# A change to a kernel

A Trainium2 kernel in raw Bass. Each change is traced through the code before it is run; then its result is given, and at the end why.

## The inputs

From the reference program:

~~~python
kernel_name = 'mk_lm_tower_d1_tok_ids1024_r4_c0cdb6'
~~~

The reference program's inputs, by name, type and shape:

~~~text
x: int32 [4, 1024]
L0_tok_coeff_weight: float32 [50257, 4]
L0_tok_base_embed_weight: float32 [4, 256]
L0_tok_lang_bias: float32 [4, 256]
L0_attn_Wv: float32 [256, 256]
L0_attn_bv: float32 [256]
L0_attn_Wo: float32 [256, 256]
L0_attn_bo: float32 [256]
L0_ffn_moe_router: float32 [256, 8]
L0_ffn_moe_w13: float32 [8, 256, 1024]
L0_ffn_moe_w2: float32 [8, 512, 256]
~~~

## The kernel

This version passes the check below. Parts that the changes do not touch are left out, as marked.

~~~python
import math
from contextlib import ExitStack
import concourse.bass as bass
from concourse import mybir
F32 = mybir.dt.float32
BF16 = mybir.dt.bfloat16
F16 = mybir.dt.float16
I32 = mybir.dt.int32
U32 = mybir.dt.uint32
ALU = mybir.AluOpType
ACT = mybir.ActivationFunctionType
X = mybir.AxisListType.X
ds = bass.ds
P = 128
NBATCH, S, D = 4, 1024, 256
T = NBATCH * S
NT = T // P
KT = S // P
H = 16
DK = D // H
NB = 4
NA = NB + 1
E, FF = 8, 512
PART = 32
NSPLIT = 6
HG = H // 4
XR0 = 64
XC0 = XR0 + NA
XROWS = XC0 + NB
QROWS = XROWS + NA * NA
ONE_PAIR = 0x3F803F80
NJ = D // DK
NR = S // NJ
# ... lines 34 to 40 left out
TROWS = 3 * P
# ... lines 42 to 45 left out
GROUPS = NBATCH * HG
GITEMS = 4 * 2 * KT
GQUADS = GITEMS // 4
ITEMS = GROUPS * GITEMS
# ... lines 50 to 74 left out
class Chain:
    def __init__(self, eng, sem):
        self.eng, self.sem, self.n = eng, sem, 0
    def __call__(self, instruction):
        self.n += 1
        instruction.then_inc(self.sem, 1)
        self.eng.wait_ge(self.sem, self.n)
def attention(g, ins, out, sem, tmp, early, late, initial):
    PS, w13, w2 = g.PS, ins["w13"], ins["w2"]
# ... lines 84 to 87 left out
    m5T, bv_s = early("m5T", [P, 2, NA]), early("bv_s", [P, 2])
    rep, kmov, m5_rows = early("rep", [P, 2, PART]), early("kmov", [P, 2, H, PART]), early("m5_rows", [P, 2, PART])
    k1, k2, kres = early("k1", [PART, H * PART], BF16), early("k2", [PART, H * PART], BF16), early("kres", [PART, H * PART])
    head_i, head_mask, mmask = early("head_i", [P, 2, H], I32), early("head_mask", [P, 2, H]), early("mmask", [P, 2, H, NA])
    mod_i, mod_sel, tri_f = early("mod_i", [P, P], I32), early("mod_sel", [P, P]), early("tri_f", [P, P])
    kn = early("kn", [XC0, NA, H])
    xtok = late("xtok", [P, KT, QROWS])
    ak_one, ak_rep = late("ak_one", [P, KT, PART], BF16), late("ak_rep", [P, KT, 4, PART], BF16)
    quad, a_res = late("quad", [P, KT, NB, NB]), late("a_res", [P, 2, KT, NA])
    tmax, csum, tvar, tseed = late("tmax", [P, KT]), late("csum", [P, KT]), late("tvar", [P, KT]), late("tseed", [P, KT], I32)
    trstd, tt = late("trstd", [P, KT]), late("tt", [P, KT])
    kq = late("kq", [QROWS, H])
    z_c, xa = xtok[:, :, XC0:XROWS], xtok[:, :, XR0:XC0]
# ... lines 101 to 107 left out
    ak_ready, xT_mm, xT_copied = sem("ak_ready"), sem("xT_mm"), sem("xT_copied")
    ak_mm, ak_copied, xq_copied = sem("ak_mm"), sem("ak_copied"), sem("xq_copied")
# ... lines 110 to 116 left out
    qf = tmp("qf", [P, 2, S], BF16)
    bo_wide, m_blk = tmp("bo_wide", [P, 2, H]), tmp("m_blk", [P, 2, 2, 2, NJ, NB])
# ... lines 119 to 122 left out
    z, z_blk = tmp("z", [P, 2, 4, NJ // 2, NB]), tmp("z_blk", [P, 2, 2, P])
# ... lines 124 to 153 left out
    folded, fold_read, rden_step = sem("folded"), sem("fold_read"), sem("rden_step")
    blk_zeroed, z_turned, z_placed = sem("blk_zeroed"), sem("z_turned"), sem("z_placed")
    heads_ready = sem("heads_ready")
    h_mm, h_copied, chosen_ready = sem("h_mm"), sem("h_copied"), sem("chosen_ready")
    rank_mm, rank_read, pos_ready = sem("rank_mm"), sem("rank_read"), sem("pos_ready")
    gap_ready, gap_done, rows_ready = sem("gap_ready"), sem("gap_done"), sem("rows_ready")
    h_stored, x_stored = [sem("h_stored0"), sem("h_stored1")], [sem("x_stored0"), sem("x_stored1")]
    noted, dve_step = [sem("noted0"), sem("noted1")], sem("p_dve_step")
    w_in, w_hi, w_lo = [sem(f"w_in{k}") for k in range(WB)], sem("w_hi"), sem("w_lo")
    wo_in, blank_in, ex_in = sem("wo_in"), sem("blank_in"), sem("ex_in")
    router_mm, router_copied = sem("router_mm"), sem("router_copied")
    blk_ready, pair_mm, pair_copied = sem("blk_ready"), sem("pair_mm"), sem("pair_copied")
    near_ready, near_mm = sem("near_ready"), sem("near_mm")
    row_ready, table_in, table_copied, table_turned = sem("row_ready"), sem("table_in"), sem("table_copied"), sem("table_turned")
    scaled, halved, hot_ready = sem("scaled"), sem("halved"), sem("hot_ready")
    idx_ready, flags_ready, zeroed = sem("idx_ready"), sem("flags_ready"), sem("zeroed")
    ACC, UB = 6, 7
    LAST = GROUPS - 1
    BC, BCT, PROD, M5T, KMOV, MMASK = range(1, 7)
    ZT, TRI, TOT = 256, 288, 288 + 2 * E
    pieces = []
    for e in range(E):
        for c in range(2):
            pieces.append((w13[e, P * c:P * c + P, :], g.w13_p[:, 0, c, e, :], g.w13_p[:, 1, c, e, :]))
    for e in range(E):
        pieces.append((w2[e].rearrange("(c p) d -> p c d", p=P), g.w2_p[:, 0, :, e, :], g.w2_p[:, 1, :, e, :]))
    PAIRS = {(1, 0): 4, (2, 1): 5, (3, 12): 6, (3, 13): 7}
    W13 = 2 * E
    BESIDE = W13 + EARLY
    def raw(n):
        piece = w_raw[:, n % WB, :]
        return piece if n < W13 else piece.rearrange("p (c d) -> p c d", c=4)
    def pieces_of(grp):
        return range(BESIDE * grp // GROUPS, BESIDE * (grp + 1) // GROUPS)
    def unit_items(u):
        return range(WIDE * u, min(WIDE * u + WIDE, ITEMS))
    def place_of(item):
        return item // GITEMS, item % (GITEMS // 2) // 4, item % GITEMS // (GITEMS // 2), item % 4
    def preparing(grp, step):
        batch = grp // HG + 1
        return batch if initial and grp % HG == step and batch < NBATCH else None
    def tile_of(grp, kk):
        return KT * (grp // HG) + 2 * (grp % HG) + kk
    def sync(sp):
        out_rows = out[0:T].rearrange("(t p) d -> p t d", p=P)
        x_rows = g.xrows.rearrange("(t p) d -> p t d", p=P)
        def load(n):
            if n >= WB:
                sp.wait_ge(w_lo, n - WB + 1)
            sp.dma_start(raw(n), pieces[n][0]).then_inc(w_in[n % WB], 16)
        def store_h(grp):
            t = tile_of(grp, 0)
            sp.wait_ge(h_copied, 2 * grp + 2)
            sp.dma_start(out_rows[:, t:t + 2], h1s[:, grp % 2, :, 0:D]).then_inc(h_stored[grp % 2], 16)
# ... lines 208 to 211 left out
        def weights_and_keys():
# ... lines 213 to 225 left out
            for n in range(NA):
                sp.dma_start(kq[XROWS + NA * n:XROWS + NA * n + NA, :],
# ... lines 228 to 230 left out
        def heads_of_batches():
            sp.wait_ge(heads_ready, 1)
            for b in range(1, NBATCH):
                sp.dma_start(g.xT[0:XR0, S * b:S * b + S], g.xT[0:XR0, 0:S]).then_inc(heads_in, 16)
        if initial:
            weights_and_keys()
        for grp in range(GROUPS):
# ... lines 238 to 251 left out
        store_x(GROUPS - 2)
        store_h(GROUPS - 1)
        store_x(GROUPS - 1)
        if initial:
            sp.wait_ge(heads_in, 16 * (NBATCH - 1))
        for k in range(2):
            sp.wait_ge(h_stored[k], 16 * (GROUPS // 2))
            sp.wait_ge(x_stored[k], 16 * (GROUPS // 2))
    def tensor(pe):
        def query_product(grp, half):
            n, b, hg = 2 * grp + half, grp // HG, grp % HG
            if n >= 1:
                pe.wait_ge(u_read, n)
            if initial and half == 0 and grp == 1:
                pe.wait_ge(pair_copied, KT // 2)
            if initial and half == 0 and hg == 0:
                pe.wait_ge(krb_ready, b + 1)
                pe.wait_ge(xq_copied, b + 1)
            if half == 0 and grp >= 2:
                pe.wait_ge(h_copied, 2 * (grp - 2) + 2)
            pe.matmul(PS[:, UB, :], g.krb[:, b % 2, P * hg:P * hg + P],
                      g.xq[:, S * b + 512 * half:S * b + 512 * half + 512], start=True, stop=True).then_inc(u_mm, 1)
        def scores(u):
            if u >= BUFS:
                pe.wait_ge(exp_done, u - BUFS + 1)
            for i, item in enumerate(unit_items(u)):
# ... lines 278 to 280 left out
                if initial and item % (HG * GITEMS) == 0:
                    pe.wait_ge(ak_copied, grp // HG + 1)
                r, k0 = slice(32 * slot, 32 * slot + 32), S * (grp // HG) + P * kt
                last = pe.matmul(PS[:, WIDE * (u % BUFS) + i, :], g.ak[r, k0:k0 + P],
                                 qf[r, grp % 2, 512 * c:512 * c + 512], start=True, stop=True)
            last.then_inc(scores_ready, 1)
        def sums(quad):
# ... lines 288 to 290 left out
            if initial and quad % (HG * GQUADS) == 0:
                pe.wait_ge(va_ready, grp // HG + 1)
            pe.wait_ge(exp_done, (4 * quad + 3) // WIDE + 1)
            for slot in range(4):
                last = pe.matmul(PS[32 * slot:32 * slot + 32, ACC, :], g.va[:, KT * (grp // HG) + kt, c, :],
                                 prob[:, (4 * quad + slot) % (RING * WIDE), :],
                                 start=kt == 0 and c == 0, stop=kt == KT - 1 and c == 1)
            last.then_inc(summed, 1)
        def fold(grp):
            pe.wait_ge(acc_copied, grp + 1)
            pe.wait_ge(u_read, min(2 * grp + 4, 2 * GROUPS))
# ... lines 302 to 307 left out
            batch = preparing(grp, 1)
            if batch is not None:
                pe.wait_ge(xT_copied, 2 * batch + 2)
            batch = preparing(grp, 2)
            if batch is not None:
# ... lines 313 to 323 left out
        def tile_rows(grp, kk):
# ... lines 325 to 329 left out
            if initial and grp == HG:
                pe.wait_ge(heads_in, 16 * (NBATCH - 1))
            if kk == 0:
                pe.wait_ge(z_placed, grp + 1)
            else:
                pe.wait_ge(h_copied, 2 * grp + 1)
            pe.matmul(PS[:, UB, 0:DE], g.xT[0:XROWS, P * t:P * t + P], g.resid[:], start=True, stop=False)
            pe.matmul(PS[:, UB, 0:DE], z_blk[:, grp % 2, kk, :], g.pair[:, t % KT, :], start=False, stop=True).then_inc(h_mm, 1)
        def last_residuals():
            for kk in range(2):
                t = tile_of(LAST, kk)
                pe.matmul(PS[:, kk, 0:DE], g.xT[0:XROWS, P * t:P * t + P], g.resid[:], start=True, stop=False)
        def last_rows():
            pe.wait_ge(z_placed, LAST + 1)
            for kk in range(2):
                t = tile_of(LAST, kk)
                pe.matmul(PS[:, kk, 0:DE], z_blk[:, LAST % 2, kk, :], g.pair[:, t % KT, :], start=False, stop=True).then_inc(h_mm, 1)
        def slot_table():
            pe.wait_ge(hot_ready, 1)
            for k in range(4):
                pe.matmul(PS[:, 0, 0:ECOLS], row_hot[:, k, :], tile_hot[:, k, :], start=k == 0, stop=False)
            pe.wait_ge(table_copied, 1)
            pe.matmul(PS[:, 0, 0:ECOLS], table_f[:], g.ident[:, 0:ECOLS], start=False, stop=True).then_inc(table_turned, 1)
        def rank(grp):
            pe.wait_ge(chosen_ready, grp + 1)
            pe.wait_ge(u_read, min(2 * grp + 6, 2 * GROUPS))
            batch = preparing(grp + 1, 1)
            if batch is not None:
# ... lines 358 to 364 stand in the diff
                pe.wait_ge(pair_copied, KT)
            pick = chosen[:].rearrange("p t e -> p (t e)")
            pe.matmul(PS[:, UB, TRI:TRI + 2 * E], g.tri_b[:], pick, start=True, stop=True)
            pe.matmul(PS[:, UB, TOT:TOT + 2 * E], g.ones_b[:], pick, start=True, stop=True).then_inc(rank_mm, 1)
        def pair_product(k):
            pe.wait_ge(blk_ready, k + 1)
            if k >= 1:
                pe.wait_ge(pair_copied, k)
            if k == 4:
                pe.wait_ge(u_read, 4)
            if k == 5:
                pe.wait_ge(xT_copied, 4)
            if k == 6:
                pe.wait_ge(u_read, 10)
            for c in range(2):
                last = pe.matmul(PS[:, UB, 0:DE], m_blk[:, k % 2, c].rearrange("p h j n -> p (h j n)"),
                                 g.woT_s[:, c, :], start=c == 0, stop=c == 1)
            last.then_inc(pair_mm, 1)
        def router_mean():
            pe.wait_ge(later_in, 64)
            pe.wait_ge(u_read, 2)
            for c in range(2):
                last = pe.matmul(PS[:, UB, 0:E], g.ones[:], g.rt_s[:, c, :], start=c == 0, stop=c == 1)
            last.then_inc(router_mm, 1)
        def router_products():
# ... lines 390 to 411 left out
        def turn_keys(batch, bank):
            pe.wait_ge(ak_ready, batch + 1)
            for t in range(KT):
                last = pe.transpose(PS[:, bank, :].bitcast(BF16)[:, P * t:P * t + P],
                                    ak_rep[:, t].rearrange("p k r -> p (k r)"), g.identb[:])
            last.then_inc(ak_mm, 1)
        def own_scores(batch, bank):
            pe.wait_ge(xT_copied, 2 * batch + 2)
            for c in range(2):
                last = pe.matmul(PS[PART * c:PART * c + H, bank, :], kq[XR0:QROWS, :],
                                 g.xT[XR0:QROWS, S * batch + 512 * c:S * batch + 512 * c + 512], start=True, stop=True)
            last.then_inc(own_mm, 1)
        def weights_and_keys():
# ... lines 425 to 445 left out
            for k in range(2):
                last = pe.matmul(PS[0:PART, 6, :], m5_rows[:, k, :], kmov[:, k].rearrange("p h r -> p (h r)"),
# ... lines 448 to 450 left out
            for k in range(2):
                last = pe.matmul(PS[:, 5, 0:H * NA], mod_sel[:], mmask[:, k].rearrange("p h n -> p (h n)"),
# ... lines 453 to 461 left out
        def after(quad):
# ... lines 463 to 484 left out
            if at in (f + 7, f + 9) and 1 <= grp < GROUPS - 1:
# ... lines 486 to 489 left out
            if at == ready and preparing(grp, 1):
                pe.wait_ge(u_read, 2 * grp + 4)
                turn_tokens(preparing(grp, 1), 0, UB)
            if at == ready and preparing(grp, 2):
                pe.wait_ge(u_read, 2 * grp + 4)
                turn_keys(preparing(grp, 2), UB)
            if at == ready and initial and grp == GROUPS - HG:
# ... lines 497 to 500 left out
            if at == 15 and preparing(grp, 1):
                pe.wait_ge(rank_read, grp)
                turn_tokens(preparing(grp, 1), 1, UB)
            if at == 15 and preparing(grp, 2):
                pe.wait_ge(rank_read, grp)
                own_scores(preparing(grp, 2), UB)
# ... lines 507 to 510 left out
        if initial:
# ... lines 512 to 517 left out
            pe.wait_ge(kq_in, 16 * NA)
# ... lines 519 to 528 left out
        for u in range(UNITS):
            if u + BUFS - 1 < UNITS:
                scores(u + BUFS - 1)
            if waiting is not None:
                after(waiting)
                waiting = None
            while 4 * quad + 3 < WIDE * u and 4 * quad + 3 < ITEMS:
                sums(quad)
                if gap_follows(quad) and quad % GQUADS != GQUADS - 1:
                    waiting = quad
                else:
                    after(quad)
                quad += 1
        if waiting is not None:
            after(waiting)
        while quad < ITEMS // 4:
            sums(quad)
            after(quad)
            quad += 1
        last_residuals()
        fold(LAST)
        turn(LAST)
        last_rows()
        rank(LAST)
        slot_table()
        pe.wait_ge(near_ready, 1)
        pe.matmul(PS[0:1, 5, 0:1], near_p[:], g.ones[:, 0:1], start=True, stop=True).then_inc(near_mm, 1)
        for n in range(12):
            pe.matmul(PS[:, 0, :], g.ones_b[:], g.ak[:, 0:512], start=True, stop=True)
    def gpsimd(pool):
        def low(n):
            pool.wait_ge(w_hi, n + 1)
            pool.tensor_tensor(pieces[n][2], raw(n), pieces[n][1], ALU.subtract).then_inc(w_lo, 1)
        def note(grp):
            pool.wait_ge(pos_ready, grp + (2 if grp < HG else 1))
            for k in range(2):
                for kk in range(2):
                    pool.indirect_dma_start(g.slots, bass.IndirectOffsetOnAxis(
                        pos_i[:, grp % 2, 2 * k + kk:2 * k + kk + 1].bitcast(U32), 0),
                        g.pair_no[:, tile_of(grp, kk), k:k + 1], None,
                        bounds_check=TROWS * P - 1, oob_is_err=True).then_inc(noted[grp % 2], 16)
        def gather(batch):
            for t in range(KT * batch, KT * batch + KT):
                pool.indirect_dma_start(g.cw[:, t, :], None, ins["coeff"],
                                        bass.IndirectOffsetOnAxis(g.xi[:, t:t + 1].bitcast(U32), 0)).then_inc(gathered[batch], 16)
        def values(batch):
            pool.wait_ge(xtok_ready, batch + 1)
# ... lines 576 to 581 stand in the diff
            step(pool.memset(g.xT[0:XR0, 0:S], 0.0))
            step(pool.memset(own_head, 1.0))
            step(pool.affine_select(own_head, own_head, [[1, S]], ALU.is_ge, 0.0, 0, -NR))
            pool.affine_select(own_head, own_head, [[-1, S]], ALU.is_ge, 0.0, NR - 1, NR).then_inc(heads_ready, 1)
            step(pool.memset(g.fold_sel[:], 0.0))
            picks = g.fold_sel[:].rearrange("p (c s r) -> p c s r", c=2, s=4)
            step(pool.affine_select(picks, picks, [[-8, 2], [-32, 4], [-1, 8]], ALU.not_equal, 1.0, 0, 1))
            step(pool.affine_select(tri_f[:], g.ones[:], [[1, P]], ALU.is_gt, 0.0, 0, -1))
            step(pool.tensor_copy(g.tri_b[:], tri_f[:]))
            step(pool.memset(g.ones_b[:], 1.0))
            step(pool.iota(g.iota_i[:], [[1, P]], 0, 0))
            step(pool.tensor_copy(g.iota_r[:], g.iota_i[:]))
            step(pool.iota(g.iota_i[:, 0:E], [[S * NBATCH, E]], 0, 0))
            step(pool.tensor_copy(g.expert_base[:], g.iota_i[:, 0:E]))
            step(pool.iota(g.iota_i[:, 0:ECOLS], [[0, ECOLS // 2], [2 * P, 2]], 2 * T, 2))
            step(pool.tensor_copy(g.spare_row[:], g.iota_i[:, 0:ECOLS]))
            step(pool.iota(g.pair_no[:], [[2 * P, NT], [1, 2]], 0, 2))
            step(pool.memset(g.blank[:], 4 * T))
            pool.sem_inc(consts_ready, 1)
        if initial:
            pool.iota(mod_i[:], [[1, P]], P, -1).then_inc(const_ready, 1)
            pool.iota(head_i[:], [[P, 2], [-DK, H]], 0, 1).then_inc(const_ready, 1)
            pool.iota(g.iota_p[:], [[0, 1]], 0, 1).then_inc(const_ready, 1)
            pool.wait_ge(x_in, 16)
            gather(0)
            gather(1)
            pool.wait_ge(va_zeroed, 1)
            values(0)
            gather(2)
            gather(3)
            constants()
        pool.memset(z_blk[:], 0.0).then_inc(blk_zeroed, 1)
        pool.wait_ge(blank_in, 16 * (TROWS // P))
        if initial:
            pool.wait_ge(qf_ready, 1)
# ... lines 617 to 622 stand in the diff
                pool.wait_ge(w_in[n % WB], 16 * (n // WB + 1))
                pool.tensor_copy(pieces[n][1], raw(n)).then_inc(w_hi, 1)
                low(n)
            if grp >= 1:
                note(grp - 1)
        for n in range(BESIDE, BESIDE + WB):
            low(n)
        pool.wait_ge(row_ready, 1)
        for k in range(2):
            pool.wait_ge(noted[k], 64 * ((GROUPS - k) // 2))
        pool.indirect_dma_start(table_s[:], None, g.table,
                                bass.IndirectOffsetOnAxis(row[:].bitcast(U32), 0),
                                bounds_check=TROWS - 1, oob_is_err=True).then_inc(table_in, 16)
        pool.wait_ge(idx_ready, 1)
        for k in range(2):
            pool.wait_ge(h_stored[k], 16 * (GROUPS // 2))
            pool.wait_ge(x_stored[k], 16 * (GROUPS // 2))
    def lows_left(pool):
        for n in range(BESIDE + WB, len(pieces)):
            pool.wait_ge(w_hi, n + 1)
            pool.tensor_tensor(pieces[n][2], raw(n), pieces[n][1], ALU.subtract).then_inc(w_lo, 1)
    def scalar(act):
        token_units = {(GITEMS * HG * (batch - 1) + 4 * 12) // WIDE: batch for batch in range(1, NBATCH)} if initial else {}
        gap_units = {(GITEMS * (grp + 2) + 4 * 9) // WIDE: grp for grp in range(GROUPS - 2)}
        def gap_exp(grp):
            act.wait_ge(gap_ready, grp + 1)
            act.activation(gap[:, grp % 2, 1, :], gap[:, grp % 2, 0, :], ACT.Exp).then_inc(gap_done, 1)
        def high(n):
            act.wait_ge(w_in[n % WB], 16 * (n // WB + 1))
            act.copy(pieces[n][1], raw(n)).then_inc(w_hi, 1)
        def exponents(batch):
            act.wait_ge(submax, batch + 1)
            act.activation(g.cw[:, KT * batch:KT * batch + KT], g.cw[:, KT * batch:KT * batch + KT], ACT.Exp).then_inc(exped, 1)
        def first_tokens():
# ... lines 657 to 660 left out
            act.copy(kn[XR0:XC0], PS[XR0:XC0, 4, :].rearrange("p (h r) -> p r h", h=H)[:, 0:NA]).then_inc(kr_ready, 1)
            act.copy(g.kr, PS[XR0:XC0, 4, :]).then_inc(kr_copied, 1)
            act.wait_ge(pe_step, 5)
            act.copy(k1[:], PS[0:PART, 6, :]).then_inc(k_halved, 1)
# ... lines 665 to 669 left out
            act.wait_ge(ak_mm, 1)
            act.wait_ge(xq_set, 1)
            act.copy(g.xq[0:32, 0:S].rearrange("p (j r) -> p j r", j=NJ),
                     PS[0:32, 2, :].bitcast(BF16).rearrange("p (r j) -> p j r", j=NJ)).then_inc(xq_copied, 1)
            act.copy(g.ak[:, 0:S], PS[:, 2, :].bitcast(BF16)).then_inc(ak_copied, 1)
# ... lines 675 to 687 left out
        gap_exp(GROUPS - 2)
# ... lines 689 to 702 left out
    def vector(dve):
        link = Chain(dve, dve_step)
# ... lines 705 to 718 left out
        def fold_out(grp):
# ... lines 720 to 723 left out
            for c in range(2):
                sums = PS[:, UB, 0:256].rearrange("p (i c s r) -> p c s i r", i=4, c=2, s=4)
                last = dve.tensor_tensor(z[:, grp % 2, :, 4 * c:4 * c + 4, :], sums[:, c, :, :, 0:NB],
                                         rden[:].rearrange("p i (c s) -> p c s i", c=2)[:, c].unsqueeze(3).to_broadcast([P, 4, 4, NB]),
                                         ALU.mult)
            last.then_inc(fold_read, 1)
        def place_blocks(grp):
            dve.wait_ge(z_turned, grp + 1)
            for i in range(2):
                src = PS[32 * i:32 * i + 32, UB, ZT:ZT + 2 * P].rearrange("p (k q r) -> p k q r", k=2, q=2)
                for jp in range(2):
                    r = NR * i + 32 * jp
                    last = dve.tensor_copy(z_blk[r:r + 32, grp % 2, :, NR * i:NR * i + NR], src[:, :, jp, :])
# ... lines 737 to 742 left out
        def choose(grp):
# ... lines 744 to 752 left out
            link(dve.tensor_tensor(picked[:], g.iota_e.unsqueeze(1).to_broadcast([P, 4, E]),
                                   top_f[:].rearrange("p k t -> p (k t)").unsqueeze(2).to_broadcast([P, 4, E]), ALU.is_equal))
            dve.tensor_tensor(chosen[:], picked[:, 0:2, :], picked[:, 2:4, :], ALU.add).then_inc(chosen_ready, 1)
        def normalise(grp):
# ... lines 757 to 770 left out
            dve.tensor_tensor(spread[:], top[:, :, 1], top[:, :, 0], ALU.subtract)
# ... lines 772 to 776 left out
        def normal_rows(grp):
# ... lines 778 to 784 left out
            dve.tensor_tensor(rows_h[:, grp % 2, :, D:2 * D], xn[:], rows_h[:, grp % 2, :, 0:D], ALU.subtract)
        def last_rows():
            dve.wait_ge(halved, 2)
            dve.tensor_tensor(rows_h[:, LAST % 2, :, D:2 * D], xn[:], rows_h[:, LAST % 2, :, 0:D], ALU.subtract)
        def last_slots():
# ... lines 790 to 792 left out
            link(dve.tensor_tensor(firsts, picked[:], first[3][:].unsqueeze(1).to_broadcast([P, 4, E]), ALU.mult))
# ... lines 794 to 817 left out
        def places_out(grp):
            dve.wait_ge(rank_read, grp + 1)
            link(dve.tensor_tensor(prod[:], picked[:].rearrange("p (k t) e -> p k (t e)", k=2),
                                   place[:].rearrange("p t e -> p (t e)").unsqueeze(1).to_broadcast([P, 2, 2 * E]), ALU.mult))
# ... lines 822 to 824 left out
            dve.tensor_copy(pos_i[:, grp % 2, :], pos[:]).then_inc(pos_ready, 1)
            dve.wait_ge(pos_ready, grp + 1)
            t = tile_of(grp, 0)
            dve.tensor_tensor(apart[:, t:t + 2, :], picked[:, 2:4, :], picked[:, 0:2, :], ALU.subtract)
            link(dve.tensor_scalar(apart_i[:], pos_i[:, grp % 2, :], 7, SLOTS - 1, ALU.logical_shift_right, ALU.bitwise_and))
            link(dve.tensor_copy(apart_f[:], apart_i[:]))
            link(dve.tensor_tensor(apart_j[:, t:t + 2], apart_f[:, 2:4], apart_f[:, 0:2], ALU.subtract))
        def tiles_out():
            count = run[:, GROUPS % 2, 0, :]
            dve.wait_ge(rank_read, GROUPS)
            link(dve.tensor_tensor(ahead[:], count, g.expert_base[:], ALU.subtract))
# ... lines 836 to 838 left out
            src = tiles
            for i, step in enumerate((1, 2, 4)):
                dve.tensor_copy(first[i][:, 0:step], src[:, 0:step])
                link(dve.tensor_tensor(first[i][:, step:], src[:, step:], src[:, 0:E - step], ALU.add))
                src = first[i]
            link(dve.tensor_tensor(first[3][:], src[:], tiles[:], ALU.subtract))
# ... lines 845 to 850 left out
        def experts_of_tiles():
            link(dve.tensor_tensor(te_f[:], g.iota_r[0:1, 0:ECOLS].unsqueeze(1).to_broadcast([1, E - 1, ECOLS]),
                                   first[3][0:1, 1:E].unsqueeze(2).to_broadcast([1, E - 1, ECOLS]), ALU.is_ge))
# ... lines 854 to 867 left out
        def near_out():
            link(dve.tensor_tensor(apart[:], apart[:], first[3][:].unsqueeze(1).to_broadcast([P, NT, E]), ALU.mult))
# ... lines 870 to 872 left out
            link(dve.tensor_scalar(near[:], near[:], 1.0, None, ALU.is_le))
            dve.reduce_sum(near_p[:], near[:], X).then_inc(near_ready, 1)
        def tokens_shifted(batch):
            cw = g.cw[:, KT * batch:KT * batch + KT]
            dve.wait_ge(gathered[batch], 16 * KT)
            link(dve.tensor_reduce(tmax[:], cw, X, ALU.max))
            dve.tensor_tensor(cw, cw, tmax[:].unsqueeze(2).to_broadcast([P, KT, NB]), ALU.subtract).then_inc(submax, 1)
        def tokens_varied(batch):
            cw = g.cw[:, KT * batch:KT * batch + KT]
            dve.wait_ge(exped, batch + 1)
            link(dve.reduce_sum(csum[:], cw, X))
            link(dve.reciprocal(csum[:], csum[:]))
            link(dve.tensor_tensor(z_c, cw, csum[:].unsqueeze(2).to_broadcast([P, KT, NB]), ALU.mult))
            link(dve.tensor_tensor(quad[:], z_c.unsqueeze(3).to_broadcast([P, KT, NB, NB]),
                                   z_c.unsqueeze(2).to_broadcast([P, KT, NB, NB]), ALU.mult))
            qv = quad[:].rearrange("p t m n -> p t (m n)")
            link(dve.tensor_tensor(qv, qv, g.vb[:].unsqueeze(1).to_broadcast([P, KT, NB * NB]), ALU.mult))
            link(dve.reduce_sum(tvar[:], qv, X))
            link(dve.tensor_scalar(tvar[:], tvar[:], 0.0, EPS, ALU.max, ALU.add))
        def tokens_normal(batch):
            link(dve.tensor_scalar(tseed[:], tvar[:].bitcast(I32), 1, None, ALU.logical_shift_right))
            link(dve.tensor_scalar(trstd[:].bitcast(I32), tseed[:], -1.0, 1597463007.0, ALU.mult, ALU.add))
            for scale in (1.0, 0.25, 0.0625):
                link(dve.scalar_tensor_tensor(tt[:], trstd[:], scale, trstd[:], ALU.mult, ALU.mult))
                link(dve.tensor_tensor(tt[:], tt[:], tvar[:], ALU.mult))
# ... lines 898 to 903 stand in the diff
            dve.tensor_tensor(xtok[:, :, XROWS:QROWS].rearrange("p t (n m) -> p t n m", n=NA),
                              xa.unsqueeze(3).to_broadcast([P, KT, NA, NA]),
                              xa.unsqueeze(2).to_broadcast([P, KT, NA, NA]), ALU.mult).then_inc(xtok_ready, 1)
        def tokens_split(batch):
            slots = ak_one[:, :, 0:NSPLIT * NA].rearrange("p t (s n) -> p t s n", n=NA)
            def twice(src):
                return src.unsqueeze(2).to_broadcast([P, KT, 2, NA])
            dve.tensor_copy(slots[:, :, 5], xa)
            link(dve.tensor_copy(slots[:, :, 0:4:3], twice(xa)))
            link(dve.tensor_tensor(a_res[:, 0], xa, slots[:, :, 0], ALU.subtract))
            link(dve.tensor_copy(slots[:, :, 1:5:3], twice(a_res[:, 0])))
            link(dve.tensor_tensor(a_res[:, 1], a_res[:, 0], slots[:, :, 1], ALU.subtract))
            link(dve.tensor_copy(slots[:, :, 2], a_res[:, 1]))
            dve.tensor_copy(ak_rep[:], ak_one[:].unsqueeze(2).to_broadcast([P, KT, 4, PART])).then_inc(ak_ready, 1)
        def tokens_out(batch, half):
            dve.wait_ge(xT_mm, 2 * batch + half + 1)
            dve.tensor_copy(g.xT[XR0:QROWS, S * batch + 512 * half:S * batch + 512 * half + 512],
                            PS[XR0:QROWS, UB, :]).then_inc(xT_copied, 1)
# ... lines 922 to 929 stand in the diff
                last = dve.tensor_reduce(own[:, c, batch:batch + 1], PS[PART * c:PART * c + H, bank, :].unsqueeze(1), X, ALU.max)
            last.then_inc(own_read, 1)
        def shift_rows(batch):
            dve.wait_ge(own_read, batch + 1)
            link(dve.tensor_tensor(own[:, 2, batch:batch + 1], own[:, 0, batch:batch + 1], own[:, 1, batch:batch + 1], ALU.max))
            link(dve.tensor_scalar(shift_p[:, batch:batch + 1], own[:, 2, batch:batch + 1], -1.0, None, ALU.mult))
            dve.tensor_scalar(g.krb[PART:PART + H, batch % 2, :], g.pat[:], shift_p[:, batch:batch + 1], None, ALU.mult).then_inc(krb_ready, 1)
        def worst_ready():
            dve.tensor_reduce(all_own[:], own[:, 2, :].unsqueeze(1), X, ALU.max).then_inc(all_ready, 1)
        def flag_out():
            dve.wait_ge(all_mm, 1)
            link(dve.tensor_reduce(worst[:, 0:1], PS[0:1, UB, 0:H], X, ALU.max))
            link(dve.tensor_scalar(worst[:, 1:2], worst[:, 0:1], SAFE, None, ALU.is_le))
            dve.tensor_scalar(g.flag[:], worst[:, 1:2], -1.0, 1.0, ALU.mult, ALU.add).then_inc(flag_set, 1)
        def weights_and_keys():
            def give(instruction):
                instruction.then_inc(dve_out, 1)
            dve.memset(g.krb[:], 0.0)
            dve.memset(g.ones[:], 1.0)
            dve.memset(xtok[:, :, 0:XR0], 0.0)
            dve.wait_ge(const_ready, 1)
            link(dve.tensor_scalar(g.ident[:], mod_i[:], float(P), None, ALU.is_equal))
            link(dve.tensor_copy(g.identb[:], g.ident[:]))
            dve.wait_ge(const_ready, 2)
            link(dve.tensor_scalar(head_i[:], head_i[:], 4, None, ALU.logical_shift_right))
# ... lines 955 to 969 left out
            give(dve.tensor_tensor(bc_bc[:], g.bcT[:].unsqueeze(3).to_broadcast([P, 2, NB, NB]),
                                   g.bcT[:].unsqueeze(2).to_broadcast([P, 2, NB, NB]), ALU.mult))
            dve.memset(g.xq[:].bitcast(U32), ONE_PAIR).then_inc(xq_set, 1)
            dve.wait_ge(pe_step, 2)
            dve.tensor_copy(m5T[:, :, NB:NA], bv_s[:].unsqueeze(2))
            give(dve.tensor_copy(m5T[:, :, 0:NB], PS[:, 1, 0:2 * NB].rearrange("p (c n) -> p c n", c=2)))
            dve.wait_ge(dve_out, M5T)
            link(dve.tensor_scalar(rep[:, :, 0:NSPLIT * NA].rearrange("p c (s n) -> p c s n", n=NA),
                                   m5T[:].unsqueeze(2).to_broadcast([P, 2, NSPLIT, NA]), 1.0 / DK ** 0.5, None, ALU.mult))
            dve.tensor_copy(m5_rows[:, :, 0:NSPLIT * NA].rearrange("p c (s n) -> p c s n", n=NA),
                            m5T[:].unsqueeze(2).to_broadcast([P, 2, NSPLIT, NA]))
            for c in range(2):
                last = dve.tensor_tensor(kmov[:, c], rep[:, c].unsqueeze(1).to_broadcast([P, H, PART]),
                                         head_mask[:, c].unsqueeze(2).to_broadcast([P, H, PART]), ALU.mult)
            give(last)
            for c in range(2):
                dve.tensor_tensor(mmask[:, c], m5T[:, c].unsqueeze(1).to_broadcast([P, H, NA]),
                                  head_mask[:, c].unsqueeze(2).to_broadcast([P, H, NA]), ALU.mult)
# ... lines 988 to 991 left out
            dve.memset(ak_one[:, :, NSPLIT * NA:PART], 0.0)
            dve.wait_ge(const_ready, 3)
            dve.tensor_copy(g.row_no[:], g.iota_p[:])
            link(dve.tensor_scalar(g.iota_p[:], g.iota_p[:], PART - 1, None, ALU.bitwise_and))
            link(dve.tensor_copy(g.part_r[:], g.iota_p[:]))
            for col, lowest in ((0, 3 * NA), (1, 5 * NA)):
# ... lines 998 to 1001 left out
            ones_at = g.pat[:].rearrange("p (h r) -> p h r", h=H)[:, :, 0:NSPLIT * NA]
            ones_at = ones_at.rearrange("p h (s n) -> p h s n", n=NA)[:, :, :, NB]
            dve.tensor_copy(ones_at, g.ident[0:H, 0:H].unsqueeze(2).to_broadcast([H, H, NSPLIT]))
# ... lines 1005 to 1011 left out
            dve.scalar_tensor_tensor(kres[:], k1[:], g.part_c[0:PART, 0:1], PS[0:PART, 6, :], ALU.mult, ALU.add).then_inc(kres_ready, 1)
            tokens_split(0)
            dve.wait_ge(kres_ready, 1)
            dve.wait_ge(k_halved, 2)
            dve.scalar_tensor_tensor(g.krb[0:PART, 0, :], k2[:], g.part_c[0:PART, 1:2], kres[:], ALU.mult, ALU.add)
# ... lines 1017 to 1019 left out
            dve.tensor_copy(g.m_rep[:].rearrange("p h n -> p (h n)"), PS[:, 5, 0:H * NA])
        def pair_blocks(k):
            for c in range(2):
                last = dve.tensor_tensor(m_blk[:, k % 2, c], g.m_rep[:, 2 * k:2 * k + 2, 0:NB].unsqueeze(2).to_broadcast([P, 2, NJ, NB]),
                                         g.j_mask[:, c].unsqueeze(1).unsqueeze(3).to_broadcast([P, 2, NJ, NB]), ALU.mult)
# ... lines 1025 to 1028 left out
        def router_out():
            dve.wait_ge(later_in, 64)
            dve.wait_ge(router_mm, 1)
            dve.scalar_tensor_tensor(rc[:], PS[:, UB, 0:E].unsqueeze(1).to_broadcast([P, 2, E]), -1.0 / D, g.rt_s[:],
# ... lines 1033 to 1036 left out
            dve.tensor_copy(bo_wide[:], g.bo_col[:].unsqueeze(2).to_broadcast([P, 2, H])).then_inc(router_copied, 1)
            dve.wait_ge(router_mm, 3)
            dve.tensor_copy(g.resid[0:H, :], PS[0:H, UB, 64:64 + DE]).then_inc(router_copied, 1)
        def pairs_first():
# ... lines 1041 to 1043 left out
            for k in range(KT // 2):
                pair_out(k)
                pair_blocks(k + 2)
        def pair_after(k):
            pair_out(k)
            if k + 2 < KT:
# ... lines 1050 to 1054 left out
        if initial:
            dve.scalar_tensor_tensor(g.krb[0:PART, 1, :], k2[:], g.part_c[0:PART, 1:2], kres[:], ALU.mult, ALU.add)
            dve.memset(g.resid[:], 0.0)
            pairs_first()
        for grp in range(GROUPS):
            if preparing(grp - 1, 1):
                tokens_out(preparing(grp - 1, 1), 1)
            if preparing(grp - 1, 2):
                own_top(preparing(grp - 1, 2), UB)
            if initial and grp in (1, 2):
                pair_after(3 + grp)
            if grp == (1 if initial else 0):
                if initial:
                    dve.wait_ge(consts_ready, 1)
                link(dve.tensor_copy(run[:, 0, 0, :], g.expert_base[:]))
            if grp >= 2:
                normalise(grp - 2)
            if grp >= 1:
                fold_out(grp - 1)
            if grp >= 2:
                normal_rows(grp - 2)
            if grp == 1:
                dve.wait_ge(blk_zeroed, 1)
            if grp >= 1:
                place_blocks(grp - 1)
            if grp >= 2:
                places_out(grp - 2)
            if grp >= 1:
                copy_rows(grp - 1, 0)
            if grp == LAST:
                rows_cleared()
            if preparing(grp, 0):
# ... lines 1087 to 1094 stand in the diff
                worst_ready()
            if grp >= 1:
                copy_rows(grp - 1, 1)
            if grp + 1 < GROUPS:
                query_features(grp + 1, 0)
            if grp >= 1:
                choose(grp - 1)
            if grp + 1 < GROUPS:
                query_features(grp + 1, 1)
# ... lines 1104 to 1109 stand in the diff
                rank_read_out(grp - 1)
                places_out(grp - 1)
                normalise(grp - 1)
# ... lines 1113 to 1122 stand in the diff
                rank_read_out(grp - 1)
            dve.wait_ge(summed, GQUADS * (grp + 1))
            dve.tensor_scalar(acc_s[:], PS[:, ACC, :], TINY, None, ALU.add).then_inc(acc_copied, 1)
        fold_out(LAST)
        place_blocks(LAST)
        copy_rows(LAST, 0)
        copy_rows(LAST, 1)
        choose(LAST)
        weigh(LAST - 1)
        rank_read_out(LAST)
        tiles_out()
        normalise(LAST)
        places_out(LAST)
        last_rows()
        weigh(LAST)
        last_slots()
        dve.wait_ge(table_in, 16)
        dve.tensor_copy(table_f[:], table_s[:]).then_inc(table_copied, 1)
        experts_of_tiles()
        slots_out()
        near_out()
        flags_out()
    return sync, gpsimd, lows_left, vector, scalar, tensor
def row_maxima(g, sem, tmp):
    PS = g.PS
    xTr, xtile = tmp("xTr", [P, T]), tmp("xtile", [XROWS, 2, P])
    part, rest = tmp("rm_part", [H, 2, 512], BF16), tmp("rm_rest", [H, 2, 512])
    u_s, rmax = tmp("u_s", [P, HG, 4, P]), tmp("rmax", [P, NT, H])
# ... lines 1151 to 1153 left out
    def sync(sp):
        sp.wait_ge(zeroed, 2)
        for k in range(4):
            sp.dma_start(xTr[32 * k:32 * k + NA, :], g.xT[XR0:XC0, 0:T]).then_inc(replicated, 16)
        sp.wait_ge(replicated, 64)
    def vector(dve):
# ... lines 1160 to 1164 left out
        with dve.Fori(0, NBATCH) as b:
            with dve.Fori(0, KT) as q:
                t = b * KT + q
# ... lines 1168 to 1171 left out
                for k in range(4):
                    r = slice(32 * k, 32 * k + 32)
                    last = dve.tensor_copy(u_s[r, :, k, :], PS[r, 0, :].rearrange("p (h q) -> p h q", h=HG))
                last.then_inc(u_copied, 1)
                for h in range(H):
                    dve.wait_ge(scored, t * H + h + 1 + FREE)
                    m = 2 + 2 * (h % 2)
                    dve.tensor_reduce(rmax[:, ds(t, 1), h], PS[:, m:m + 2, :].rearrange("p b k -> p (b k)").unsqueeze(1), X, ALU.max).then_inc(maxed, 1)
        dve.wait_ge(maxed, NT * H + FREE)
        dve.tensor_scalar(rmax[:], rmax[:], -1.0, None, ALU.mult).then_inc(negated, 1)
        link = Chain(dve, taken)
# ... lines 1183 to 1185 left out
        for n in range(8):
            dve.wait_ge(turned, n + 1)
            shift = PS[0:H, n, :]
            spread = g.xq[:, S * (n // 2):S * (n // 2) + S].rearrange("p (j r) -> p r j", j=NJ)[:, 32 * (n % 2):32 * (n % 2) + 32, :]
            link(dve.tensor_copy(part[:, 0], shift))
            link(dve.tensor_tensor(rest[:, 0], shift, part[:, 0], ALU.subtract))
            link(dve.tensor_copy(part[:, 1], rest[:, 0]))
            link(dve.tensor_tensor(rest[:, 1], rest[:, 0], part[:, 1], ALU.subtract))
            dve.tensor_copy(spread[32:32 + H], part[:, 0].rearrange("p (r j) -> p r j", j=NJ))
            dve.tensor_copy(spread[64:64 + H], part[:, 1].rearrange("p (r j) -> p r j", j=NJ))
            link(dve.tensor_copy(spread[96:96 + H], rest[:, 1].rearrange("p (r j) -> p r j", j=NJ)))
    def tensor(pe):
# ... lines 1198 to 1200 left out
        with pe.Fori(0, NBATCH) as b:
            with pe.Fori(0, KT) as q:
                t = b * KT + q
                pe.wait_ge(tile_in, t + 1)
                pe.wait_ge(u_copied, t + FREE)
                for k in range(HG):
# ... lines 1207 to 1210 left out
                for h in range(H):
                    m = 2 + 2 * (h % 2)
                    pe.wait_ge(maxed, t * H + max(h - 1, 0) + FREE)
                    for c in range(2):
                        last = pe.matmul(PS[:, m + c, :], u_s[:, h // 4, h % 4, :],
                                         xTr[:, ds(b * S + c * 512, 512)], start=True, stop=True)
# ... lines 1217 to 1223 left out
def experts(g, out, sem, tmp, lows_left):
    PS = g.PS
# ... lines 1226 to 1383 left out
    def vector(dve):
# ... lines 1385 to 1393 left out
        def halved(k, j):
# ... lines 1395 to 1397 left out
            dve.tensor_tensor(halves[:, k, 1], hid[:], halves[:, k, 0], ALU.subtract).then_inc(hid_split, 1)
        def body(i, last):
            for k in range(XBUF):
# ... lines 1401 to 1403 left out
                else:
                    dve.wait_ge(hi_ready, 1)
                    dve.tensor_tensor(hidT[:, k, 4:8, :], PS[:, HTB, :].rearrange("p (c r) -> p c r", c=4), hidT[:, k, 0:4, :],
                                      ALU.subtract).then_inc(lo_ready, 1)
# ... lines 1408 to 1410 left out
def tower(nc, ins, out):
    with ExitStack() as whole:
# ... lines 1413 to 1415 left out
        def sem(name):
            if name not in made:
                made[name] = whole.enter_context(nc.semaphore(name))
            return made[name]
        g = Parts()
        g.PS = whole.enter_context(nc.psum_tensor("PS", [P, 8, 512], F32))
        g.xrows = nc.dram_tensor("xrows", (T, XW), I32, kind="Internal").ap()
        g.slots = nc.dram_tensor("slots", (TROWS * P, 1), I32, kind="Internal").ap()
        g.table = g.slots.rearrange("(a b) o -> a (b o)", b=P)
# ... lines 1425 to 1440 left out
        g.pair, g.resid = held("pair", [P, KT, DE]), held("resid", [XROWS, DE])
        g.xT = held("xT", [QROWS, T])
        few = held("few", [P, H * PART // 2 + DE])
        g.kr = few[XR0:XC0, 0:H * PART]
        g.woT_s, g.bt_ext, g.bcT = held("woT_s", [P, 2, DE]), few[0:NB, H * PART // 2:], held("bcT", [P, 2, NB])
        g.rt_s, g.bo_col, g.bo_s = held("rt_s", [P, 2, E]), held("bo_col_s", [P, 2]), held("bo_s", [1, D])
        g.m_rep, g.j_mask = held("m_rep", [P, H, NA]), held("j_mask", [P, 2, NJ])
        g.krb, g.pat, g.xq = held("krb", [P, 2, H * PART], BF16), few[0:H, 0:H * PART // 2].bitcast(BF16), held("xq", [P, T], BF16)
        g.ak = held("ak", [P, T], BF16)
        g.va = held("va", [P, NT, 2, PART])
# ... lines 1451 to 1475 left out
        def again(eng, run, *programs):
            run(eng)
            needed = eng.value_load(g.flag[0:1, 0:1], min_val=0, max_val=1)
            with eng.If(needed > 0):
                for n, program in enumerate(programs):
                    meet(eng, n + 1)
                    if program is not None:
# ... lines 1483 to 1502 left out
def kernel(**inputs):
# ... lines 1504 to 1530 left out
    return r.results[0]["out"][:T].reshape(NBATCH, S, D)
~~~

## The check

Each version is built for the chip and then run in the instruction-level simulator with its race detector on. The run must end, and the outputs must be finite and agree with the reference within bounds. A version can fail by a data race, a semaphore race, a deadlock, NaN or inf, wrong values, a read of memory that it has not written, or a refusal by the build. The simulator fills memory that was never written with NaN and refuses most reads of bytes that still belong to an earlier tile.

## Change 1, to the kernel above

~~~diff
--- before.py
+++ after.py
@@ -358,7 +358,7 @@
                 pe.wait_ge(xT_copied, 2 * batch + 1)
             batch = preparing(grp + 1, 2)
             if batch is not None:
-                pe.wait_ge(xq_copied, batch + 1)
+                pe.wait_ge(ak_copied, batch + 1)
             if initial and grp + 1 == GROUPS - HG:
                 pe.wait_ge(flag_set, 1)
             if initial and grp == 2:
@@ -576,6 +576,23 @@
             for c in range(2):
                 last = pool.tensor_copy(g.va[:, KT * batch:KT * batch + KT, c, 8 * c:8 * c + NA], xa)
             last.then_inc(va_ready, 1)
+        split = Chain(pool, sem("a_pool_split"))
+        def tokens_split(batch):
+            slots = ak_one[:, :, 0:NSPLIT * NA].rearrange("p t (s n) -> p t s n", n=NA)
+            def twice(src):
+                return src.unsqueeze(2).to_broadcast([P, KT, 2, NA])
+            pool.wait_ge(ak_mm, batch)
+            pool.tensor_copy(slots[:, :, 5], xa)
+            split(pool.tensor_copy(slots[:, :, 0:4:3], twice(xa)))
+            split(pool.tensor_tensor(a_res[:, 0], xa, slots[:, :, 0], ALU.subtract))
+            split(pool.tensor_copy(slots[:, :, 1:5:3], twice(a_res[:, 0])))
+            split(pool.tensor_tensor(a_res[:, 1], a_res[:, 0], slots[:, :, 1], ALU.subtract))
+            split(pool.tensor_copy(slots[:, :, 2], a_res[:, 1]))
+            pool.tensor_copy(ak_rep[:], ak_one[:].unsqueeze(2).to_broadcast([P, KT, 4, PART])).then_inc(ak_ready, 1)
+        def queries(batch):
+            pool.wait_ge(ak_copied, batch + 1)
+            pool.tensor_copy(g.xq[0:32, S * batch:S * batch + S].rearrange("p (j r) -> p j r", j=NJ),
+                             g.ak[0:32, S * batch:S * batch + S].rearrange("p (r j) -> p j r", j=NJ)).then_inc(xq_copied, 1)
         def constants():
             step = Chain(pool, pool_step)
             own_head = g.xT[0:H, 0:S]
@@ -617,6 +634,9 @@
         for grp in range(GROUPS):
             if preparing(grp, 2) is not None:
                 values(preparing(grp, 2))
+                tokens_split(preparing(grp, 2))
+            if preparing(grp, 3) is not None:
+                queries(preparing(grp, 3))
             if initial and grp == GROUPS - HG:
                 pool.wait_ge(krb_ready, NBATCH)
             for n in pieces_of(grp):
@@ -898,6 +918,7 @@
                 link(dve.scalar_tensor_tensor(trstd[:], tt[:], -3.0, trstd[:], ALU.add, ALU.mult))
             if batch >= 1:
                 dve.wait_ge(va_ready, batch)
+                dve.wait_ge(ak_ready, batch)
             else:
                 dve.memset(xa[:, :, NB:NA], 1.0)
             link(dve.scalar_tensor_tensor(xa[:, :, 0:NB], z_c, -0.125, trstd[:].unsqueeze(2).to_broadcast([P, KT, NB]), ALU.mult, ALU.mult))
@@ -922,8 +943,6 @@
         def keys_out(batch):
             dve.wait_ge(ak_mm, batch + 1)
             dve.tensor_copy(g.ak[:, S * batch:S * batch + S], PS[:, UB, :].bitcast(BF16)).then_inc(ak_copied, 1)
-            dve.tensor_copy(g.xq[0:32, S * batch:S * batch + S].rearrange("p (j r) -> p j r", j=NJ),
-                            PS[0:32, UB, :].bitcast(BF16).rearrange("p (r j) -> p j r", j=NJ)).then_inc(xq_copied, 1)
         def own_top(batch, bank):
             dve.wait_ge(own_mm, batch + 1)
             for c in range(2):
@@ -1087,8 +1106,6 @@
                 tokens_shifted(preparing(grp, 0))
             if preparing(grp, 1):
                 tokens_normal(preparing(grp, 1))
-            if preparing(grp, 2):
-                tokens_split(preparing(grp, 2))
             if preparing(grp, 3):
                 shift_rows(preparing(grp, 3))
             if initial and grp == GROUPS - HG:
@@ -1104,6 +1121,10 @@
             if initial and grp == 3:
                 pair_after(6)
                 pair_after(7)
+            if preparing(grp, 1):
+                tokens_out(preparing(grp, 1), 0)
+            if preparing(grp, 2):
+                keys_out(preparing(grp, 2))
             if grp >= 2:
                 weigh(grp - 2)
             if grp == LAST:
@@ -1113,10 +1134,6 @@
                 normal_rows(grp - 1)
             if preparing(grp, 0):
                 tokens_varied(preparing(grp, 0))
-            if preparing(grp, 1):
-                tokens_out(preparing(grp, 1), 0)
-            if preparing(grp, 2):
-                keys_out(preparing(grp, 2))
             if initial and grp == GROUPS - HG:
                 flag_out()
             if 1 <= grp < LAST:
~~~

### Trace

1. The hunks in order.
 - PE `rank`: for `preparing(grp + 1, 2)`, the wait moves from `xq_copied` to `ak_copied`. It guards bank UB (7).
 - Pool: new chain `a_pool_split`, new `tokens_split(batch)` writing `ak_one`, `a_res` and `ak_rep` and raising `ak_ready`, and new `queries(batch)` copying `g.ak[0:32]` to `g.xq[0:32]` and raising `xq_copied`.
 - Pool loop: `tokens_split` after `values` at step 2, and `queries` at step 3.
 - DVE token code, `batch >= 1`: an added wait `ak_ready >= batch` before `xa` is rewritten.
 - DVE `keys_out`: the xq copy out of PSUM is removed.
 - DVE loop: `tokens_split` at step 2 is removed.
 - DVE loop: `tokens_out(…, 0)` and `keys_out` move up, ahead of `weigh(grp - 2)`.
 - DVE loop: their old places are removed.

2. Constants: HG = 4 and GROUPS = 16. `preparing(grp, 2)` is non-None at grp 2, 6, 10 with batches 1, 2, 3. `preparing(grp, 3)` is non-None at 3, 7, 11.

3. `rank`: does UB stay guarded? In step 2 of batch 1, PE writes the transposes to UB, and `keys_out` is now their only reader. Its `.then_inc(ak_copied, 1)` takes the count from 1 (the scalar copy of batch 0) to 2, and `rank` waits for `batch + 1` = 2. The Pool copy reads SBUF, so the bank is free at that count.

4. Pool operands: `xa`, `ak_one`, `a_res`, `ak_rep`, `g.ak` and `g.xq` are all SBUF, so the ban on GpSimd touching PSUM is respected. Shapes: `slots[:, :, 0:4:3]` is [P, 8, 2, 5] and `twice(xa)` is the same. In `queries`, the source viewed (r j) and the destination viewed (j r) are both [32, 16, 64]. The old code read PSUM rows 0:32 through the same view, and `g.ak` holds those same bf16 values.

5. Data order inside the new split: the DVE memset of the padding in `ak_one` precedes DVE's `tokens_split(0)`, whose `ak_ready` = 1 leads to `ak_mm` = 1. Pool waits `ak_mm >= batch`, here 1, before its first write. The slot 5 copy carries no increment of its own; do Q7 cores leave it open? The following chained copy completes only when every core has finished its share, and each core takes its instructions in turn. The later `split` waits therefore cover slot 5 before `ak_rep` reads it.

6. Reuse of `xa`: DVE rewrites it for batch 2 at grp 5 after `va_ready >= 2` and `ak_ready >= 2`. The second is raised by the last Pool instruction of split 1, after the `xa` reads. The dropped same-engine order is replaced by this added wait.

7. Can `ak_ready` = 2 be produced in time? Who needs it: `turn_keys(1)` does `pe.wait_ge(ak_ready, batch + 1)`, which is 2, and then raises `ak_mm` to 2. DVE in group 2 calls `keys_out(1)`, whose first line is `dve.wait_ge(ak_mm, batch + 1)`, again 2. So DVE cannot leave group 2 before Pool finishes `tokens_split(1)`.

8. Pool's path to `tokens_split(1)`, by hand.
 - Iteration 0: no preparing step for Pool; pieces only; `if grp >= 1` is false, so no note.
 - Iteration 1: no values; pieces; then `note(0)`.
 - Iteration 2: `values(1)`, then `tokens_split(1)`.
 Pool therefore passes `note(0)` first. Its first line is `pool.wait_ge(pos_ready, grp + (2 if grp < HG else 1))`, which for grp 0 is `pos_ready >= 2`.

9. Who raises `pos_ready` to 2? `places_out(grp)` ends its copy with `.then_inc(pos_ready, 1)` and then does `dve.wait_ge(pos_ready, grp + 1)`, so `places_out(0)` gives 1 and `places_out(1)` gives 2. In the DVE loop the call is `if grp >= 2: places_out(grp - 2)`: `places_out(0)` in group 2 and `places_out(1)` in group 3. The other loop call, `places_out(grp - 1)`, stands in the region of `if grp == LAST`. Could a left-out line raise the count? The self-wait at exactly `grp + 1` uses the count as this instruction's own completion, which fits only one increment per group.

10. The circle closes.
 - DVE group 2, `keys_out(1)`, waits for `ak_mm` 2.
 - PE `turn_keys(1)` waits for `ak_ready` 2.
 - Pool's `tokens_split(1)` stands behind `note(0)`, which waits for `pos_ready` 2.
 - `places_out(1)` is in DVE group 3, behind `keys_out(1)`.
 DVE's queue is strict FIFO and Pool's waits hold its stream, so nothing slips past. The exact quad where PE issues `turn_keys` (line left out) does not matter.

11. Did the old code have this circle? `ak_ready` 2 came from DVE's own `tokens_split(1)` in group 2. From Pool `values(1)` was late, and its `va_ready` 2 is wanted by `sums` at group 4 and by DVE at group 5. Pool, released in DVE group 3, met both. The two-group lag of the early notes was harmless while Pool fed nothing from behind them in group 2.

12. For batch 2 at grp 6, Pool must pass `note(4)`, which waits for `pos_ready >= 5`, given by `places_out(4)` in DVE group 6, ahead of `keys_out(2)`. That trip would be satisfiable, so the trouble is specific to the early groups.

13. Moved `tokens_out` and `keys_out`: both still follow `query_features(grp + 1, 1)`, which brings `u_read` to 2·grp + 4, the count PE wants before its transposes. The move adds no second circle, and does not help `keys_out(1)`, which remains ahead of group 3.

14. Weighing: memory order, operand legality and PSUM guards hold in the printed lines. The circular wait at group 2, batch 1 holds on every schedule and comes before any output of that batch. The forecast is a hang with `ak_ready` at 1, `ak_mm` at 1 and `pos_ready` at 1.

Verdict before the run: it deadlocks (chance of passing: 4 in 100).

### Result

The version deadlocked.

~~~text
DeadlockException: Deadlock detected!
simulate(): machine quiescent with 33 timeline(s) still parked — deadlock:
  core 0 I-12851: parked on SemWait { wait: SyncWait { sync_type: semaphore, id: 124, ant_name: Some("ak_ready"), wait_mode: sem_ge_imm, wait_value: Some(2), wait_reg: None }, receive_overhead_ns: 29 }
  core 0 I-5122: parked on SemWait { wait: SyncWait { sync_type: semaphore, id: 127, ant_name: Some("ak_mm"), wait_mode: sem_ge_imm, wait_value: Some(2), wait_reg: None }, receive_overhead_ns: 7 }
[cut]
~~~

## Trying a fix

Step 10 found this circle: `ak_ready` 2 and `ak_mm` 2 cannot arrive while `tokens_split(1)` stands behind `note(0)`, which waits for `pos_ready` 2. The rest of the message is cut. The same slip stands once more: `queries(1)` follows `note(1)`, hence `pos_ready` 3 from DVE group 4, though the features of group 4 likely need it in group 3. Both calls must precede those notes.

~~~diff
--- before.py
+++ after.py
@@ -633,9 +633,9 @@
             pool.wait_ge(qf_ready, 1)
         for grp in range(GROUPS):
-            if preparing(grp, 2) is not None:
-                values(preparing(grp, 2))
-                tokens_split(preparing(grp, 2))
-            if preparing(grp, 3) is not None:
-                queries(preparing(grp, 3))
+            if preparing(grp + 1, 2) is not None:
+                values(preparing(grp + 1, 2))
+                tokens_split(preparing(grp + 1, 2))
+            if preparing(grp + 1, 3) is not None:
+                queries(preparing(grp + 1, 3))
             if initial and grp == GROUPS - HG:
                 pool.wait_ge(krb_ready, NBATCH)
~~~

Split 1 now runs in Pool iteration 1, ahead of `note(0)`, and needs only `xtok_ready` 2 from DVE group 1. Queries 1 runs in iteration 2, ahead of `note(1)`, when `ak_copied` is 2. Batches 2 and 3 still meet their counts, and each later increment stays behind earlier waits. The risk is a left-out SP load or store order, since the weight pieces of iterations 1, 5 and 9 now follow the split, or a race that the deadlock hid. Chance of passing: 82 in 100.

The patched version passed the check.

The run confirms that the patched version ends and passes; it was not run on a chip. It cures the circle, and the change stays whole. Weight pieces of iterations 1, 5 and 9 now wait behind the split. "needs only `xtok_ready` 2" is false: `pool.wait_ge(ak_mm, batch)` stands there too, met during setup. "must precede" is too strong: lowering the early count in `note` would open the circle in the printed lines. The `queries` circle, a guess over left-out lines, was not tested alone.

## Why change 1 failed

The deciding rule comes from the code: a producer placed in Pool's stream inherits every wait before it, and none may need a step behind its own consumer. Before the change DVE split the keys itself, in its own order, and in the printed lines nothing that Pool raised in its loop was wanted by DVE or PE before group 4.

A chip would hang too: the Trainium skill's page on debugging hangs names an unsatisfiable set of semaphore waits as a cause. No run on a chip is shown here.

The trace in hindsight. The forecast was right. Steps 8 to 10 decided it, and they hold. Step 12 holds as well: `note(4)` wants 5, which `places_out(4)` gives in DVE group 6 before `keys_out(2)`. The message confirms both waits for 2; its printed part does not show `pos_ready`. Steps 9 and 13 lean partly on left-out lines, among them three of `places_out` and the body of `query_features`. The trace named no second circle; the first try named a likely one at `queries(1)`, which no run showed. The patched version keeps the moved copies and the `ak_ready` wait unchanged.

To carry over. When work that raises a semaphore moves to another engine's queue, list every wait that queue meets before the new producer, in the first loop trips as in the later ones, and check that none needs a step that any engine reaches only after the producer's work is consumed. Early-trip special cases such as `2 if grp < HG else 1` need their own count.
